# A change to a kernel

A Trainium2 kernel in raw Bass. Each change is traced through the code before it is run; then its result is given, and at the end why.

## The kernel

This version passes the check below. Parts that the changes do not touch are left out, as marked.

~~~python
from contextlib import ExitStack
import concourse.bass as bass
from concourse import mybir
P = 128
CH = 4
SRC = CH
NB = 8
REL = 16
PARTS = 3
LN_EPS = 1e-5
SKIP = 1 << 20
SLOTS = 4
PAIR = 2
ALU = mybir.AluOpType
ACT = mybir.ActivationFunctionType
F32 = mybir.dt.float32
BF16 = mybir.dt.bfloat16
I32 = mybir.dt.int32
U32 = mybir.dt.uint32
U8 = mybir.dt.uint8
AX_X = mybir.AxisListType.X
def need(eng, sem, count):
    if isinstance(count, int) and count <= 0:
        return
    eng.wait_ge(sem, count)
class Chain:
    def __init__(self, eng, sem):
        self.eng, self.sem, self.count, self.base = eng, sem, 0, 0
    def mark(self, ins):
        ins.then_inc(self.sem, 1)
        self.count += 1
        return self.count
    def need(self, at):
        self.eng.wait_ge(self.sem, self.base + at)
    def link(self, ins):
        self.need(self.mark(ins))
def run_steps(eng, plan, step, chain=None, marks=()):
    marks = list(marks)
    for first, last, looped in plan:
        if not looped:
            for s in range(first, last + 1):
                step(0, s)
            continue
        assert first % SLOTS == 0 and (last - first + 1) % SLOTS == 0
        loops = (last - first + 1) // SLOTS
        with eng.Fori(0, loops) as i:
            if chain:
                before, base, per_pass = chain.count, chain.base, marks.pop(0)
                chain.base = i * per_pass + base
            for c in range(first, first + SLOTS):
                step(i, c)
        if chain:
            assert chain.count - before == per_pass, ("marks in a pass", chain.count - before)
            chain.base = base + (loops - 1) * per_pass
def gnn_kernel(nc, x, src_cols, dst_cols, dst_next_cols, dst_rows, dst_prev_rows, type_line,
               weight_cols, pool_w, pool_b, ln_pool_g, ln_pool_b, final_w, final_b, ln_final_g, ln_final_b,
               coeff_raw, weight, comp, bias, out):
    N, D = x.shape
    TILES = src_cols.shape[1]
    EP = TILES * P
    ROWS = CH * P
    DENSE = -(-N // ROWS)
    TAIL = (N - (DENSE - 1) * ROWS) // CH
    EDGE = -(-TILES // CH)
    GROUPS = DENSE + EDGE
    LAST_TILES = TILES - (EDGE - 1) * CH
    PAIRS = TILES // PAIR
    assert DENSE == TILES and D == P and (N - (DENSE - 1) * ROWS) % CH == 0 and TILES % PAIR == 0
    LAST_A = GROUPS + 6
    LOOP_A = 2 * SLOTS
    LOOP_A_END = LOOP_A + (DENSE - 2 - LOOP_A) // SLOTS * SLOTS
    LOOP_E = -(-(DENSE + 7) // SLOTS) * SLOTS
    LOOP_E_END = LOOP_E + (GROUPS - 1 - LOOP_E) // SLOTS * SLOTS
    PLAN_A = [(0, LOOP_A - 1, False), (LOOP_A, LOOP_A_END - 1, True), (LOOP_A_END, LOOP_E - 1, False),
              (LOOP_E, LOOP_E_END - 1, True), (LOOP_E_END, LAST_A, False)]
    LAST_C = PAIRS + 3
    LOOP_C = 2 * SLOTS
    LOOP_C_END = LOOP_C + (PAIRS - 2 - LOOP_C) // SLOTS * SLOTS
    PLAN_C = [(0, LOOP_C - 1, False), (LOOP_C, LOOP_C_END - 1, True), (LOOP_C_END, LAST_C, False)]
    x1_table = nc.dram_tensor("x1_table", [N, D], F32).ap()
    mask_line = nc.dram_tensor("mask_line", [1, TILES * P], U8).ap()
    x_dst_table = nc.dram_tensor("x_dst_table", [P, TILES * D], F32).ap()
    with ExitStack() as ctx:
        def sb(name, shape, dt=F32):
            return ctx.enter_context(nc.sbuf_tensor(name, shape, dt))
        def sem(name):
            return ctx.enter_context(nc.semaphore(name))
# ... lines 88 to 107 left out
        idx = sb("idx", [P, SLOTS, CH], I32)
        same_next = sb("same_next", [P, TILES])
        e_scale = sb("e_scale", [P, TILES])
        e_weight = sb("e_weight", [P, TILES])
        inv_deg = sb("inv_deg", [P, TILES])
        same_prev = sb("same_prev", [P, EP], U8)
        onehot = sb("onehot", [PARTS * REL, EP], BF16)
        d_cur = sb("d_cur", [TILES, P], I32)
        d_prev = sb("d_prev", [TILES, P], I32)
        carry = sb("carry", [1, 3, P])
        carry_col = sb("carry_col", [TILES, 1])
        same_rows = sb("same_rows", [TILES, P], U8)
        rows = sb("rows", [P, SLOTS, CH + 1, D])
        x_dst = sb("x_dst", [P, SLOTS, D])
        xT = sb("xT", [P, 2, CH + 1, D])
        hp = sb("hp", [P, D])
        pooled = sb("pooled", [P, 2, D])
        work = sb("work", [P, 8 * CH, D])
        agg_now = sb("agg_now", [P, 2, CH, D])
        outb = sb("outb", [P, 2, CH, D])
        junk = sb("junk", [P, 2, CH, D], BF16)
        bn = sb("bn", [P, 2 * CH + 1, 6])
        st = sb("st", [P, 8, 3 * CH + 1])
        ysq = sb("ysq", [P, 2, CH])
        agg_all = sb("agg_all", [P, EDGE * CH, D])
        y_root = sb("y_root", [P, EDGE * CH * D])
        w_raw = y_root[:, 0:12 * D].rearrange("p (w d) -> p w d", w=12)
        zero = hp
        x1 = work[:, 0:2 * CH, :].rearrange("p (b c) d -> p b c d", b=2)
        x1T = work[:, 2 * CH:4 * CH, :].rearrange("p (b c) d -> p b c d", b=2)
        hn = work[:, 4 * CH:8 * CH, :].rearrange("p (b c) d -> p b c d", b=4)
        agg_line = agg_all[:, :, :].rearrange("p t d -> p (t d)")
        types = agg_line.bitcast(I32)
        biases, rest = outb[0:PARTS, 0, 0:3, :], outb[0:PARTS, 1, :, :]
        split = x1[0:PARTS, :, :, :].rearrange("p b c d -> p (b c d)").bitcast(BF16)
        seg = agg_now[0:TILES, :, :, :].rearrange("p b c d -> p (b c) d")
        prod = work[:, :, :].rearrange("p (b m t) d -> p b m t d", b=2, m=NB)
        sums = agg_now[:, 0, :, :].rearrange("p (b t) d -> p b t d", b=2)
        y_rows = agg_now[:, 1, :, :].rearrange("p (b t) d -> p b t d", b=2)
        ps = ctx.enter_context(nc.psum_tensor("ps", [P, 8, 512], F32))
        def banks(a, n):
            return ps[:, a:a + n, :].rearrange("p b n -> p (b n)")
        XT, H = banks(0, 2), [banks(2, 1), banks(3, 1)]
        HD, HG = H
        VT, HE, PT = banks(4, 1), ps[:, 5, 0:D], ps[:, 5, D:2 * D]
        Y = [banks(6, 1), banks(7, 1)]
        CB = [banks(0, 2), banks(2, 2)]
        GT, MT, ST = banks(4, 1), [banks(5, 1), banks(6, 1)], banks(7, 1)
        names = ("weights_in", "soft_in", "vectors_in", "bases_in", "rows_of_dst_in", "index_in", "edges_in", "mask_made", "mask_stored",
                 "masks_in", "types_in", "onehot", "const_ready", "ident_ready", "scat_ready",
                 "setup_dve", "bases_dve", "soft_dve", "soft_act", "pe_a", "act_a", "pe_b", "pe_bg", "pe_e", "dve_h", "dve_q", "act_q", "dve_m",
                 "dve_t", "dve_te", "pool_b", "pool_p", "dve_v", "act_x", "pe_c", "pe_cp", "act_c", "dve_scan", "pe_d",
                 "act_y", "act_o", "dve_own", "idx_ready", "deg_dve", "deg_pe", "c_own", "pe_g", "act_g",
                 "pe_cb", "dve_prod", "pe_m", "dve_y", "dve_sum", "pe_s", "dve_r", "act_r", "act_out")
        S = {n: sem(n) for n in names}
        def sems(name, n):
            return [sem(f"{name}{j}") for j in range(n)]
        rows_in, dst_in, src_in = sems("rows_in", SLOTS), sems("dst_in", SLOTS), sems("src_in", SLOTS)
        dst_stored = sems("dst_stored", SLOTS)
        x1_stored, x1_scattered, out_stored = sems("x1_stored", 2), sems("x1_scattered", 2), sems("out_stored", 2)
        x1_in, out_scattered = sems("x1_in", SLOTS), sems("out_scattered", SLOTS)
        full = (DENSE - 1) * ROWS
        x_groups, x1_groups, out_groups = (
            t[0:full, :].rearrange("(g p c) d -> g p (c d)", p=P, c=CH) for t in (x, x1_table, out))
        x_tail, x1_tail, out_tail = (t[full:N, :].rearrange("(p c) d -> p (c d)", c=CH) for t in (x, x1_table, out))
        W_TOP, W_BOT, W_POOL, W_ROOT, W_BASE, W_GAM = 0, 1, 2, 3, 4, 12
        GAM_F, BET_F, GAM_P, BET_P = 3, 4, 5, 6
        N_CONST = 6
        EARLY = (LOOP_E_END - DENSE) * CH * P
        RES, ROOT = CH + 1, 2 * CH + 1
        def cols(a, b):
            return slice(a * D, b * D)
        def is_group(c, k):
            return 0 <= c - k < GROUPS
        def is_dense(c, k):
            return 0 <= c - k < DENSE
        def is_tile(c, k):
            return 0 <= c - k < TILES
        def since(i, c, first, every):
            assert (c - first) % every == 0
            return SLOTS // every * i + (c - first) // every
        block = ctx.enter_context(nc.Block())
        @block.sync
        def _(sp):
            def load(i, c):
                g, slot = SLOTS * i + c, c % SLOTS
                flat = rows[:, slot, 0:CH, :].rearrange("p c d -> p (c d)")
                if c == DENSE - 1:
                    into, of = flat[0:TAIL], x_tail
                elif c < DENSE:
                    into, of = flat, x_groups[g]
                elif c == GROUPS - 1:
                    into, of = flat[:, 0:LAST_TILES * D], x_dst_table[:, (g - DENSE) * CH * D:TILES * D]
                else:
                    into, of = flat, x_dst_table[:, bass.ds((g - DENSE) * CH * D, CH * D)]
                sp.dma_start(into, of).then_inc(rows_in[slot], 16)
            for w, ap in ((W_TOP, final_w[0:D, :]), (W_POOL, pool_w), (W_BOT, final_w[D:2 * D, :]),
                          (W_ROOT, weight[NB])):
                sp.dma_start(w_raw[:, w, :], ap).then_inc(S["weights_in"], 16)
            sp.dma_start(vec_raw[:, 2, :], pool_b.broadcast_to([P, D])).then_inc(S["weights_in"], 16)
            load(0, 0)
            sp.dma_start(w_raw[:, W_BASE:W_BASE + NB, :], weight[0:NB].rearrange("b k n -> k b n")) \
                .then_inc(S["bases_in"], 16)
            def step(i, c):
                s = SLOTS * i + c
                b = c % 2
                if is_group(c, -1) and c + 1 < DENSE - 1:
                    need(sp, S["dve_v"], s - 2)
                    load(i, c + 1)
                if c == 0:
                    sp.wait_ge(S["mask_made"], 1)
                    sp.dma_start(mask_line.rearrange("o (t e) -> (o t) e", e=P), same_rows[:, :]).then_inc(S["mask_stored"], 16)
                    sp.wait_ge(S["mask_stored"], 16)
                    sp.dma_start(same_prev[:, :], mask_line.broadcast_to([P, EP])).then_inc(S["masks_in"], 16)
                if is_tile(c, 0):
                    slot = c % SLOTS
                    sp.wait_ge(dst_in[slot], 16 * since(i, c + SLOTS, slot, SLOTS))
                    sp.dma_start(x_dst_table[:, bass.ds(s * D, D)], x_dst[:, slot, :]).then_inc(dst_stored[slot], 16)
                if c + 1 in (DENSE, DENSE + 2):
                    for j in range(SLOTS):
                        sp.wait_ge(dst_stored[j], 16 * (len(range(j, TILES, SLOTS)) - (c + 1 == DENSE)))
                if is_group(c, -1) and c + 1 >= DENSE - 1:
                    need(sp, S["dve_v"], s - 2)
                    load(i, c + 1)
                if c == LOOP_E_END:
                    sp.wait_ge(S["act_a"], c)
                    sp.dma_start(types[0:PARTS * REL, 0:EARLY], type_line[:, 0:EARLY].broadcast_to([PARTS * REL, EARLY])) \
                        .then_inc(S["types_in"], 16)
                if c == GROUPS:
                    sp.wait_ge(S["act_a"], GROUPS)
                    sp.dma_start(types[0:PARTS * REL, EARLY:EP], type_line[:, EARLY:EP].broadcast_to([PARTS * REL, EP - EARLY])) \
                        .then_inc(S["types_in"], 16)
                if is_dense(c, 4):
                    sp.wait_ge(S["act_x"], s - 3)
                    b_ = x1[:, b, :, :].rearrange("p c d -> p (c d)")
                    tail = c - 4 == DENSE - 1
                    sp.dma_start(x1_tail if tail else x1_groups[s - 4], b_[0:TAIL] if tail else b_) \
                        .then_inc(x1_stored[b], 16)
                if is_dense(c, 7):
                    sp.wait_ge(S["act_o"], s - 6)
                    b_ = outb[:, b, :, :].rearrange("p c d -> p (c d)")
                    tail = c - 7 == DENSE - 1
                    sp.dma_start(out_tail if tail else out_groups[s - 7], b_[0:TAIL] if tail else b_) \
                        .then_inc(out_stored[b], 16)
            run_steps(sp, PLAN_A, step)
        @block.gpsimd
        def _(pool):
# ... lines 255 to 268 left out
            def fetch(*pairs):
                for to, of in pairs:
                    pool.tensor_copy(to, of).then_inc(S["idx_ready"], 1)
            def indirect(*args):
                pool.nop(nofuse=True)
                return pool.indirect_dma_start(*args, bounds_check=last_node, oob_is_err=False)
            def by(slot, n):
                return bass.IndirectOffsetOnAxis(ap=idx[:, slot, n:n + 1].bitcast(U32), axis=0)
            def gather(i, c):
                t, slot = SLOTS * i + c, c % SLOTS
                fetch((idx[:, slot, 0:1], src_i[:, bass.ds(t, 1)]), (idx[:, slot, 1:2], dst_i[:, bass.ds(t, 1)]))
                pool.wait_ge(S["idx_ready"], 2 * t + 2)
                indirect(rows[:, slot, SRC, :], None, x[:, :], by(slot, 0)).then_inc(src_in[slot], 16)
                indirect(x_dst[:, slot, :], None, x[:, :], by(slot, 1)).then_inc(dst_in[slot], 16)
            gather(0, 0)
            gather(0, 1)
            def step(i, c):
                s = SLOTS * i + c
                b = c % 2
                if c == 1:
                    pool.wait_ge(S["vectors_in"], 16 * 3)
                if is_tile(c, 1):
                    pool.wait_ge(S["dve_te"], s)
                    q = pooled[:, b, :]
                    pool.tensor_tensor(q, q, vec_raw[:, BET_P, :], ALU.add).then_inc(S["pool_p"], 1)
                if is_dense(c, 1):
                    pool.wait_ge(S["dve_t"], s)
                    h = hn[:, (c - 1) % SLOTS, :, :]
                    pool.tensor_tensor(h, h, vec_raw[:, BET_F:BET_F + 1, :].broadcast_to([P, CH, D]),
                                       ALU.add).then_inc(S["pool_b"], 1)
                if is_tile(c, -2):
                    slot = (c + 2) % SLOTS
                    need(pool, S["pe_a"], s - 1)
                    if c + 2 >= SLOTS:
                        pool.wait_ge(dst_stored[slot], 16 * since(i, c + 2, slot, SLOTS))
                    gather(i, c + 2)
                if is_group(c, 4) and not is_dense(c, 4):
                    n = LAST_TILES if c - 4 == GROUPS - 1 else CH
                    if c - 4 == DENSE:
                        pool.wait_ge(S["scat_ready"], 1)
                        for j in range(2):
                            pool.wait_ge(x1_stored[j], 16 * (DENSE // 2))
                    slot, d = c % SLOTS, s - 4 - DENSE
                    fetch((idx[:, slot, 0:n], scat_i[:, bass.ds(d * CH, n)]))
                    pool.wait_ge(S["idx_ready"], 2 * TILES + d + 1)
                    pool.wait_ge(S["act_x"], s - 3)
                    for m in range(n):
                        indirect(x1_table[:, :], by(slot, m), x1[:, b, m, :], None).then_inc(x1_scattered[b], 16)
# ... lines 317 to 323 left out
            FETCHED = 2 * TILES + EDGE
            def gather_x1(i, c):
                q, slot = SLOTS * i + c, c % SLOTS
                for n in range(PAIR):
                    indirect(rows[:, slot, n, :], None, x1_table[:, :], by(slot, n)).then_inc(x1_in[slot], 16)
            def fetch_pair(i, c):
                fetch((idx[:, c % SLOTS, 0:PAIR], src_i[:, bass.ds((SLOTS * i + c) * PAIR, PAIR)]))
            for c in range(2):
                fetch_pair(0, c)
                pool.wait_ge(S["idx_ready"], FETCHED + c + 1)
                gather_x1(0, c)
            def step_c(i, c):
# ... lines 336 to 344 left out
                if out_:
                    pool.wait_ge(S["act_out"], s - 3)
                    fetch((idx[:, slot, PAIR:2 * PAIR], scat_i[:, bass.ds((s - 4) * PAIR, PAIR)]))
                    new += 1
                pool.wait_ge(S["idx_ready"], FETCHED + fetched + new)
                if in_:
                    gather_x1(i, c + 2)
# ... lines 352 to 359 left out
        def _(pe):
            pe.wait_ge(S["ident_ready"], 1)
            pe.wait_ge(S["const_ready"], N_CONST)
            def step(i, c):
                s = SLOTS * i + c
                slot, b = c % SLOTS, c % 2
                def dense_products(bank, bias_row, w, edge):
                    pe.matmul(bank, ones3[:, :], bias3[:, bias_row, :], start=True, stop=False,
                              skip_group_check=True)
                    for m in range(CH):
                        last = pe.matmul(bank[:, cols(m, m + 1)], xT[:, 1 - b, m, :], w_cen[:, w, :],
                                         start=False, stop=not edge, skip_group_check=True)
                        if edge:
                            last = pe.matmul(bank[:, cols(m, m + 1)], agg_now[:, 1 - b, m, :],
                                             w_cen[:, W_BOT, :], start=False, stop=True, skip_group_check=True)
                    return last
                if c == 1:
                    pe.wait_ge(S["setup_dve"], 1)
                if is_dense(c, 1):
                    pe.wait_ge(S["act_a"], s)
                    need(pe, S["dve_h"], s - 1)
                    dense_products(HD, 0, W_TOP, False).then_inc(S["pe_b"], 1)
                elif is_group(c, 1):
                    pe.wait_ge(S["act_a"], s)
                    pe.wait_ge(S["dve_h"], DENSE)
                    pe.wait_ge(S["dve_t"], s - 2)
                    dense_products(H[1 - b], 0, W_TOP, True).then_inc(S["pe_b"], 1)
                if is_tile(c, 2):
                    pe.wait_ge(S["pool_p"], s - 1)
                    need(pe, S["dve_scan"], s - 2)
                    pe.transpose(PT, pooled[:, 1 - b, :], ident[:, :]).then_inc(S["pe_cp"], 1)
                if is_tile(c, 1):
                    pe.matmul(HE, xT[:, 1 - b, SRC, :], w_cen[:, W_POOL, :],
                              start=True, stop=True).then_inc(S["pe_e"], 1)
                if is_dense(c, 1):
                    need(pe, S["dve_t"], s - 1)
                    dense_products(HG, 2, W_GAM, False).then_inc(S["pe_bg"], 1)
                if is_group(c, 0):
                    need(pe, S["act_a"], s)
                    pe.wait_ge(rows_in[slot], 16 * since(i, c + SLOTS, slot, SLOTS))
                    if is_tile(c, 0):
                        pe.wait_ge(src_in[slot], 16 * since(i, c + SLOTS, slot, SLOTS))
                    for m in range(CH + 1 if is_tile(c, 0) else CH):
                        last = pe.transpose(XT[:, cols(m, m + 1)], rows[:, slot, m, :], ident[:, :])
                    last.then_inc(S["pe_a"], 1)
                if c == 5:
                    pe.wait_ge(S["deg_dve"], 4)
                if is_group(c, 5):
                    pe.wait_ge(S["act_x"], s - 4)
                    need(pe, S["act_c"], s - 5)
                    for m in range(CH):
                        last = pe.transpose(VT[:, cols(m, m + 1)], x1[:, 1 - b, m, :], ident[:, :])
                    last.then_inc(S["pe_c"], 1)
                if is_group(c, 6):
                    pe.wait_ge(S["act_c"], s - 5)
                    need(pe, S["act_o"], s - 7)
                    pe.matmul(Y[b], ones3[:, :], bias3[:, 1, :], start=True, stop=False, skip_group_check=True)
                    for m in range(CH):
                        last = pe.matmul(Y[b][:, cols(m, m + 1)], x1T[:, 1 - b, m, :], w_cen[:, W_ROOT, :],
                                         start=False, stop=True, skip_group_check=True)
                    last.then_inc(S["pe_d"], 1)
                if c in degree_products:
                    degree_products[c]()
            def ends():
                pe.wait_ge(S["deg_dve"], 1)
                pe.matmul(GT[0:1, 0:TILES], seg[:, 1, P - 1:P], ident[0:TILES, 0:TILES], start=True, stop=True)
                pe.matmul(GT[0:1, P:P + TILES], seg[:, 2, P - 1:P], ident[0:TILES, 0:TILES], start=True, stop=True) \
                    .then_inc(S["deg_pe"], 1)
            def carries():
                pe.wait_ge(S["deg_dve"], 2)
                pe.matmul(GT[0:TILES, 0:1], carry[0:1, 2, 0:TILES], one[0:1, 0:1], start=True, stop=True) \
                    .then_inc(S["deg_pe"], 1)
            def to_columns():
                pe.wait_ge(S["deg_dve"], 3)
                pe.transpose(GT[:, 0:TILES], seg[:, 4, :], ident[0:TILES, 0:TILES]).then_inc(S["deg_pe"], 1)
            degree_products = {0: ends, 1: carries, 2: to_columns}
            run_steps(pe, PLAN_A, step)
            pe.wait_ge(S["act_o"], GROUPS)
            pe.wait_ge(S["dve_scan"], TILES)
            pe.wait_ge(S["dve_t"], GROUPS)
            pe.wait_ge(S["onehot"], 2)
            def step_c(i, c):
# ... lines 442 to 451 left out
                if c < PAIRS:
                    need(pe, S["act_g"], s)
                    pe.wait_ge(x1_in[slot], 16 * PAIR * since(i, c + SLOTS, slot, SLOTS))
                    for n in range(PAIR):
                        last = pe.transpose(GT[:, cols(n, n + 1)], rows[:, slot, n, :], ident[:, :])
                    last.then_inc(S["pe_g"], 1)
                def coefficients(n):
                    if c < PAIRS:
                        need(pe, S["dve_prod"], PAIR * (s - 1) + n + 1)
                        for m in range(NB):
                            last = pe.matmul(CB[n][:, cols(m, m + 1)], comp_rep[:, m, :],
                                             onehot[:, bass.ds((s * PAIR + n) * P, P)], start=True, stop=True,
                                             skip_group_check=True)
                        last.then_inc(S["pe_cb"], 1)
                coefficients(0)
                if 0 <= c - 3 < PAIRS:
                    pe.wait_ge(S["dve_sum"], s - 2)
                    need(pe, S["dve_y"], s - 3)
                    for n in range(PAIR):
                        last = pe.transpose(ST[:, cols(n, n + 1)], sums[:, 1 - b, n, :], ident[:, :])
                    last.then_inc(S["pe_s"], 1)
                coefficients(1)
            run_steps(pe, PLAN_C, step_c)
        @block.scalar
        def _(act):
            for tile, ap in ((src_i, src_cols), (dst_i, dst_cols)):
                act.dma_start(tile[:, :], ap).then_inc(S["index_in"], 16)
            vectors = (final_b, bias, pool_b, ln_final_g, ln_final_b, ln_pool_g, ln_pool_b)
            for v in (0, 1, GAM_F):
                act.dma_start(vec_raw[:, v, :], vectors[v].broadcast_to([P, D])).then_inc(S["weights_in"], 16)
            act.dma_start(soft[:, 0:1], coeff_raw.broadcast_to([P, 1])).then_inc(S["soft_in"], 16)
            act.dma_start(e_weight[:, :], weight_cols).then_inc(S["soft_in"], 16)
            for v in (GAM_P, BET_P, BET_F):
                act.dma_start(vec_raw[:, v, :], vectors[v].broadcast_to([P, D])).then_inc(S["vectors_in"], 16)
            act.dma_start(dst_n[:, :], dst_next_cols).then_inc(S["edges_in"], 16)
            for k in range(PARTS):
                act.dma_start(comp_raw[k * REL:(k + 1) * REL, :], comp).then_inc(S["edges_in"], 16)
            act.wait_ge(S["soft_dve"], 1)
            nc.scalar.activation(soft[:, 2:3], soft[:, 1:2], ACT.Exp, scale=-1.0).then_inc(S["soft_act"], 1)
            act.wait_ge(S["soft_act"], 1)
            nc.scalar.activation(soft[:, 3:4], soft[:, 2:3], ACT.Ln, bias=1.0).then_inc(S["soft_act"], 1)
            nc.scalar.activation(soft[:, 6:7], soft[:, 2:3], ACT.Sqrt)
            def step(i, c):
                s = SLOTS * i + c
                b = c % 2
                if is_group(c, 0):
                    act.wait_ge(S["pe_a"], s + 1)
                    need(act, S["pe_b"], s - 1)
                    if is_dense(c, 2):
                        act.wait_ge(S["pe_bg"], s - 1)
                    n = CH + 1 if is_tile(c, 0) else CH
                    if not is_dense(c, 0):
                        act.wait_ge(S["dve_scan"], TILES - 2 if c < DENSE + 2 else TILES)
                        nc.scalar.copy(agg_now[:, b, :, :], agg_all[:, bass.ds((s - DENSE) * CH, CH), :])
                    nc.scalar.copy(xT[:, b, 0:n, :].rearrange("p c d -> p (c d)"), XT[:, cols(0, n)]) \
                        .then_inc(S["act_a"], 1)
                if 1 <= c <= GROUPS + 3:
                    act.wait_ge(S["dve_q"], s)
                    if is_group(c, 5):
                        act.wait_ge(S["act_x"], s - 4)
                    if is_group(c, 8):
                        act.wait_ge(S["act_o"], s - 7)
                    nc.scalar.activation(st[:, 7, :], st[:, 6, :], ACT.Sqrt).then_inc(S["act_q"], 1)
                if is_group(c, 5):
                    act.wait_ge(S["pe_c"], s - 4)
                    need(act, S["pe_d"], s - 6)
                    nc.scalar.copy(x1T[:, b, :, :].rearrange("p c d -> p (c d)"), VT).then_inc(S["act_c"], 1)
                if is_group(c, 4):
                    act.wait_ge(S["dve_m"], s - 3)
                    need(act, S["pe_c"], s - 5)
                    if is_dense(c, 6):
                        act.wait_ge(x1_stored[b], 16 * since(i, c, 4 + b, 2))
                    elif is_group(c, 6):
                        act.wait_ge(x1_scattered[b], 16 * CH * since(i, c, DENSE + 4 + (b + DENSE + 4) % 2, 2))
                    for m in range(CH):
                        last = nc.scalar.activation(x1[:, b, m, :], hn[:, (c - 4) % SLOTS, m, :], ACT.Identity,
                                                    bias=st[:, 3, m:m + 1], scale=st[:, 7, RES + m:RES + m + 1])
                    last.then_inc(S["act_x"], 1)
                if is_dense(c, 6):
                    act.wait_ge(S["pe_d"], s - 5)
                    need(act, S["dve_q"], s - 1)
                    for m in range(CH):
                        last = nc.scalar.activation(junk[:, b, m, :], Y[b][:, cols(m, m + 1)], ACT.Square,
                                                    accum_out=ysq[:, b, m:m + 1])
                    last.then_inc(S["act_y"], 1)
                if is_dense(c, 7):
                    act.wait_ge(S["act_q"], s)
                    if c >= 9:
                        act.wait_ge(out_stored[b], 16 * since(i, c, 8 - b, 2))
                    for m in range(CH):
                        last = nc.scalar.activation(outb[:, b, m, :], Y[1 - b][:, cols(m, m + 1)], ACT.Copy,
                                                    scale=st[:, 7, ROOT + m:ROOT + m + 1])
                    last.then_inc(S["act_o"], 1)
                elif is_group(c, 7):
                    act.wait_ge(S["pe_d"], s - 6)
                    nc.scalar.copy(y_root[:, bass.ds((s - 7 - DENSE) * CH * D, CH * D)], Y[1 - b]) \
                        .then_inc(S["act_o"], 1)
            run_steps(act, PLAN_A, step)
            def step_c(i, c):
                s = SLOTS * i + c
                b = c % 2
                if c < PAIRS:
                    act.wait_ge(S["pe_g"], s + 1)
                    need(act, S["dve_prod"], PAIR * (s - 1))
                    nc.scalar.copy(xT[:, b, 0:PAIR, :].rearrange("p c d -> p (c d)"), GT[:, 0:PAIR * D]) \
                        .then_inc(S["act_g"], 1)
                if 0 <= c - 4 < PAIRS:
                    act.wait_ge(S["dve_r"], s - 3)
                    need(act, S["act_out"], s - 4)
                    nc.scalar.activation(st[:, 7, 0:PAIR], st[:, 6, 0:PAIR], ACT.Sqrt).then_inc(S["act_r"], 1)
                    act.wait_ge(S["act_r"], s - 3)
                    if c >= 8:
                        act.wait_ge(out_scattered[c % SLOTS], 16 * PAIR * since(i, c, 4 + c % SLOTS, SLOTS))
                    for n in range(PAIR):
                        last = nc.scalar.activation(outb[:, b, PAIR * (c // 2 % 2) + n, :], y_rows[:, b, n, :],
                                                    ACT.Copy, scale=st[:, 7, n:n + 1])
                    last.then_inc(S["act_out"], 1)
            run_steps(act, PLAN_C, step_c)
        @block.vector
        def _(dve):
            own = Chain(dve, S["dve_own"])
            own.mark(dve.memset(bn[:, :, :], 0.0))
            own.mark(dve.memset(ysq[:, :, :], 0.0))
            own.mark(dve.memset(st[:, :, :], 0.0))
            def centre(to, of, mean):
                n = to.shape[1]
                own.link(dve.tensor_reduce(mean, of, AX_X, ALU.add))
                own.link(dve.tensor_scalar(mean, mean, 1.0 / D, None, ALU.mult))
                own.mark(dve.tensor_tensor(to, of, mean.unsqueeze(2).broadcast_to([P, n, D]), ALU.subtract))
# ... lines 581 to 588 left out
            def split3(value, parts, rem, masks, n):
                own.link(dve.tensor_copy(parts[0], value))
                own.link(dve.tensor_tensor(rem[0], value, parts[0], ALU.subtract))
                own.link(dve.tensor_copy(parts[1], rem[0]))
                own.link(dve.tensor_tensor(rem[1], rem[0], parts[1], ALU.subtract))
                own.link(dve.tensor_copy(parts[2], rem[1]))
                own.link(dve.tensor_scalar(rem[0], parts[0], masks[0:n, 0:1], None, ALU.mult))
                for k in range(1, PARTS):
                    own.link(dve.scalar_tensor_tensor(rem[0], parts[k], masks[0:n, k:k + 1], rem[0],
                                                      ALU.mult, ALU.add))
# ... lines 599 to 604 left out
            own.link(dve.memset(deg[:, 0:1], 0.0))
            dve.tensor_tensor_scan(pos, deg, deg, 0.0, ALU.mult, ALU.add).then_inc(S["deg_dve"], 1)
            dve.wait_ge(S["weights_in"], 16 * 8)
            dve.wait_ge(S["soft_in"], 16 * 2)
            own.link(dve.tensor_scalar(soft[:, 4:5], soft[:, 0:1], -1.0, None, ALU.mult))
            dve.tensor_tensor(soft[:, 1:2], soft[:, 0:1], soft[:, 4:5], ALU.max).then_inc(S["soft_dve"], 1)
            dve.wait_ge(S["ident_ready"], 1)
            own.mark(dve.tensor_tensor(w_raw[:, W_ROOT, :], w_raw[:, W_ROOT, :], ident[:, :], ALU.add))
            centre(vec_cen[:, :, :], vec_raw[:, 0:3, :], row_mean[:, 12:15])
            centre(w_cen[:, 0:W_BASE, :], w_raw[:, 0:W_BASE, :], row_mean[:, 0:W_BASE])
            own.link(dve.tensor_copy(biases[:, 0:2, :], vec_cen[0:PARTS, 0:2, :]))
            own.mark(dve.tensor_tensor(biases[:, 2, :], vec_cen[0:PARTS, 0, :], vec_raw[0:PARTS, GAM_F, :], ALU.mult))
            own.link(dve.tensor_tensor(w_cen[:, W_GAM, :], w_cen[:, W_TOP, :], vec_raw[:, GAM_F, :], ALU.mult))
            parts = [split[:, k * 3 * D:(k + 1) * 3 * D].rearrange("p (v d) -> p v d", v=3) for k in range(PARTS)]
            split3(biases, parts, [rest[:, 0:3, :], work[0:PARTS, 12:15, :]], part_mask[:, 0, :], PARTS)
            for v in range(3):
                last = dve.tensor_copy(bias3[:, v, :].rearrange("p (c d) -> p c d", c=CH),
                                       rest[:, v:v + 1, :].broadcast_to([PARTS, CH, D]))
                own.mark(last) if v < 2 else last.then_inc(S["setup_dve"], 1)
            dve.wait_ge(S["soft_act"], 2)
            own.link(dve.tensor_scalar(soft[:, 5:6], soft[:, 0:1], 0.0, soft[:, 3:4], ALU.max, ALU.add))
            own.link(dve.tensor_scalar(e_scale[:, :], e_weight[:, :], soft[:, 5:6], 1.0, ALU.mult, ALU.add))
            K3 = PARTS * REL
            def tile_ends():
                dve.wait_ge(S["deg_pe"], 1)
                own.mark(dve.tensor_scalar(carry[:, 0, 0:TILES], GT[0:1, 0:TILES], 1.0, None, ALU.add))
                own.link(dve.tensor_copy(carry[:, 1, 0:TILES], GT[0:1, P:P + TILES]))
                dve.tensor_tensor_scan(carry[:, 2, 1:TILES], carry[:, 1, 0:TILES - 1], carry[:, 0, 0:TILES - 1], 0.0,
                                       ALU.mult, ALU.add).then_inc(S["deg_dve"], 1)
            def inverse_degrees():
                dve.wait_ge(S["deg_pe"], 2)
                own.link(dve.tensor_copy(carry_col[:, :], GT[0:TILES, 0:1]))
                own.link(dve.scalar_tensor_tensor(pos, run, carry_col[:, 0:1], pos, ALU.mult, ALU.add))
                own.link(dve.tensor_scalar(deg, pos, 1.0, None, ALU.add))
                dve.reciprocal(seg[:, 4, :], deg).then_inc(S["deg_dve"], 1)
            def degree_columns():
                dve.wait_ge(S["deg_pe"], 3)
                dve.tensor_copy(inv_deg[:, :], GT[:, 0:TILES]).then_inc(S["deg_dve"], 1)
                dve.wait_ge(S["index_in"], 16 * 2)
                dve.wait_ge(S["edges_in"], 16 * (1 + PARTS))
                own.link(dve.tensor_tensor(same_next[:, :], dst_i[:, :], dst_n[:, :], ALU.is_equal))
                dve.scalar_tensor_tensor(scat_i[:, :], same_next[:, :], float(SKIP), dst_i[:, :],
                                         ALU.mult, ALU.add).then_inc(S["scat_ready"], 1)
            def bases():
                dve.wait_ge(S["bases_in"], 16)
                centre(w_cen[:, W_BASE:W_BASE + NB, :], w_raw[:, W_BASE:W_BASE + NB, :], row_mean[:, 4:4 + NB])
            def basis_coefficients():
                split3(comp_raw[:, :], [comp_split[:, k, :] for k in range(PARTS)],
                       [comp_rest[:, k, :] for k in range(2)], part_mask[:, 1, :], K3)
                own.link(dve.tensor_copy(comp_rep[:, :, :], comp_rest[:, 0, :].unsqueeze(2).broadcast_to([K3, NB, P])))
                own.link(dve.tensor_scalar(rel_id[:, :], part_mask[0:K3, 1, 1:2], -float(REL), part_id[0:K3, :],
                                           ALU.mult, ALU.add))
                own.link(dve.scalar_tensor_tensor(rel_id[:, :], part_mask[0:K3, 1, 2:3], -float(2 * REL),
                                                  rel_id[:, :], ALU.mult, ALU.add))
            def one_hot(a, z, loads):
                dve.wait_ge(S["types_in"], 16 * loads)
                dve.tensor_scalar(onehot[:, a:z], types[0:K3, a:z], rel_id[:, 0:1], None,
                                  ALU.is_equal).then_inc(S["onehot"], 1)
            beside = {0: tile_ends, 1: inverse_degrees, 2: degree_columns, GROUPS + 3: basis_coefficients}
            def moments(a, b):
                me, m2e, mo, m2o = (bn[:, a:b, k] for k in (1, 2, 4, 5))
                at = own.mark(dve.tensor_tensor(st[:, 0, a:b], me, mo, ALU.subtract))
                own.mark(dve.scalar_tensor_tensor(st[:, 1, a:b], m2e, D * LN_EPS, m2o, ALU.add, ALU.add))
                return at
            def spread(a, b):
                return own.mark(dve.scalar_tensor_tensor(st[:, 2, a:b], st[:, 0, a:b], 0.25, st[:, 0, a:b],
                                                         ALU.mult, ALU.mult))
            def variance(a, b):
                return own.mark(dve.scalar_tensor_tensor(st[:, 5, a:b], st[:, 1, a:b], 1.0 / D, st[:, 2, a:b],
                                                         ALU.mult, ALU.add))
            bases()
            dve.wait_ge(S["vectors_in"], 16 * 3)
            def step(i, c):
                s = SLOTS * i + c
                b = c % 2
                if is_group(c, 1):
                    dve.wait_ge(S["pe_b"], s)
                    bank = HD if is_dense(c, 1) else H[1 - b]
                    for m in range(CH):
                        last = own.mark(dve.bn_stats(bn[:, m, :], bank[:, cols(m, m + 1)])) if m < CH - 1 \
                            else dve.bn_stats(bn[:, m, :], bank[:, cols(m, m + 1)]).then_inc(S["dve_h"], 1)
                if is_tile(c, 1):
                    dve.wait_ge(S["pe_e"], s)
                    hp_at = own.mark(dve.scalar_tensor_tensor(hp[:, :], HE, e_scale[:, bass.ds(s - 1, 1)],
                                                              vec_cen[:, 2, :], ALU.mult, ALU.add))
                if is_tile(c, 2):
                    if c == 2:
                        dve.wait_ge(S["masks_in"], 16)
                    dve.wait_ge(S["pe_cp"], s - 1)
                    need(dve, S["dve_scan"], s - 2)
                    first = 0.0 if c == 2 else agg_line[:, bass.ds((s - 2) * P - 1, 1)]
                    dve.tensor_tensor_scan(agg_line[:, bass.ds((s - 2) * P, P)], same_prev[:, bass.ds((s - 2) * P, P)],
                                           PT, first, ALU.mult, ALU.max).then_inc(S["dve_scan"], 1)
                if is_tile(c, 1):
                    own.need(hp_at)
                    own.mark(dve.bn_stats(bn[:, SRC, :], hp[:, :]))
                def residual_stats(a, z):
                    if is_group(c, 3):
                        if a == 0:
                            own.need(before_residual)
                            dve.wait_ge(S["dve_v"], s - 2)
                        for m in range(a, z):
                            own.mark(dve.bn_stats(bn[:, RES + m, :], hn[:, (c - 3) % SLOTS, m, :]))
                if 1 <= c <= GROUPS + 3:
                    own.need(own.count)
                    if is_group(c, 1):
                        dve.wait_ge(S["dve_h"], s)
                    at = moments(0, ROOT)
                    if is_group(c, 4):
                        need(dve, S["dve_m"], s - 4)
                        own.mark(dve.tensor_tensor(st[:, 3, RES:ROOT], bn[:, RES:ROOT, 1], bn[:, RES:ROOT, 4],
                                                   ALU.add))
                    before_residual = own.count
                    own.need(at)
                    at = spread(0, ROOT)
                    if is_dense(c, 7):
                        dve.wait_ge(S["act_y"], s - 6)
                        own.mark(dve.tensor_scalar(st[:, 5, ROOT:ROOT + CH], ysq[:, 1 - b, :], 1.0 / D, LN_EPS,
                                                   ALU.mult, ALU.add))
                    residual_stats(0, 1)
                    own.need(at)
                    at = variance(0, ROOT)
                    residual_stats(1, 2)
                    own.need(at)
                    n = ROOT + CH if is_dense(c, 7) else ROOT
                    dve.reciprocal(st[:, 6, 0:n], st[:, 5, 0:n]).then_inc(S["dve_q"], 1)
                if is_group(c, 2) and not is_dense(c, 2):
                    h = hn[:, (c - 2) % SLOTS, :, :]
                    dve.wait_ge(S["dve_t"], s - 1)
                    beta_at = own.mark(dve.tensor_tensor(
                        h, h, vec_raw[:, BET_F:BET_F + 1, :].broadcast_to([P, CH, D]), ALU.add))
                residual_stats(2, CH)
                if 1 <= c <= GROUPS + 3:
                    dve.wait_ge(S["act_q"], s)
                if is_group(c, 4):
                    dve.scalar_tensor_tensor(st[:, 3, 0:CH], st[:, 3, RES:ROOT], -0.5, st[:, 7, RES:ROOT],
                                             ALU.mult, ALU.mult).then_inc(S["dve_m"], 1)
                if is_tile(c, 1):
                    need(dve, S["pe_cp"], s - 2)
                    dve.scalar_tensor_tensor(pooled[:, b, :], hp[:, :], st[:, 7, SRC:SRC + 1],
                                             vec_raw[:, GAM_P, :], ALU.mult, ALU.mult).then_inc(S["dve_te"], 1)
                if is_group(c, 2):
                    if is_dense(c, 2):
                        dve.wait_ge(S["pool_b"], s - 1)
                    else:
                        own.need(beta_at)
                    h = hn[:, (c - 2) % SLOTS, :, :].rearrange("p c d -> p (c d)")
                    dve.scalar_tensor_tensor(
                        h, h, 0.0, rows[:, (c - 2) % SLOTS, 0:CH, :].rearrange("p c d -> p (c d)"),
                        ALU.max, ALU.add).then_inc(S["dve_v"], 1)
                if is_group(c, 1):
                    need(dve, S["act_x"], s - 4)
                    if is_dense(c, 1):
                        dve.wait_ge(S["pe_bg"], s)
                        last = dve.tensor_tensor(
                            hn[:, (c - 1) % SLOTS, :, :], HG.rearrange("p (c d) -> p c d", c=CH),
                            st[:, 7, 0:CH].unsqueeze(2).broadcast_to([P, CH, D]), ALU.mult)
                    for m in range(0 if is_dense(c, 1) else CH):
                        last = dve.scalar_tensor_tensor(hn[:, (c - 1) % SLOTS, m, :], H[1 - b][:, cols(m, m + 1)],
                                                        st[:, 7, m:m + 1], vec_raw[:, GAM_F, :],
                                                        ALU.mult, ALU.mult)
                        if m < CH - 1:
                            own.mark(last)
                    last.then_inc(S["dve_t"], 1)
                if c in beside:
                    beside[c]()
            run_steps(dve, PLAN_A, step, own, (SLOTS * 15, SLOTS * 16))
            one_hot(0, EARLY, 1)
            one_hot(EARLY, EP, 2)
            own = Chain(dve, S["c_own"])
            def step_c(i, c):
                s = SLOTS * i + c
                b = c % 2
                last_pair = 0 <= c - 4 < PAIRS
                def product(n):
                    if 0 <= c - 1 < PAIRS:
                        dve.wait_ge(S["pe_cb"], PAIR * (s - 1) + n + 1)
                        if n == 0:
                            dve.wait_ge(S["act_g"], s)
                            need(dve, S["pe_m"], s - 3)
                        dve.tensor_tensor(prod[:, 1 - b, :, n, :], CB[n].rearrange("p (m d) -> p m d", m=NB),
                                          xT[:, 1 - b, n:n + 1, :].broadcast_to([P, NB, D]), ALU.mult) \
                           .then_inc(S["dve_prod"], 1)
                if last_pair:
                    dve.wait_ge(S["pe_s"], s - 3)
                    need(dve, S["act_out"], s - 5)
                    for n in range(PAIR):
                        t = (s - 4) * PAIR + n
                        last = dve.scalar_tensor_tensor(y_rows[:, b, n, :], ST[:, cols(n, n + 1)],
                                                        inv_deg[:, bass.ds(t, 1)], y_root[:, bass.ds(t * D, D)],
                                                        ALU.mult, ALU.add)
                    last.then_inc(S["dve_y"], 1)
                    dve.wait_ge(S["dve_y"], s - 3)
                    for n in range(PAIR):
                        at = own.mark(dve.bn_stats(bn[:, n, :], y_rows[:, b, n, :]))
                product(0)
                if last_pair:
                    own.need(at)
                    at = moments(0, PAIR)
                if 0 <= c - 3 < PAIRS:
                    dve.wait_ge(S["pe_m"], s - 2)
                    need(dve, S["pe_s"], s - 4)
                    need(dve, S["dve_sum"], s - 3)
                    first = 0.0 if c == 3 else sums[:, b, PAIR - 1, D - 1:D]
                    dve.tensor_tensor_scan(sums[:, 1 - b, :, :].rearrange("p t d -> p (t d)"),
                                           same_prev[:, bass.ds((s - 3) * PAIR * P, PAIR * P)],
                                           MT[1 - b][:, 0:PAIR * D], first, ALU.mult, ALU.add) \
                       .then_inc(S["dve_sum"], 1)
                if last_pair:
                    own.need(at)
                    at = spread(0, PAIR)
                product(1)
                if last_pair:
                    own.need(at)
                    own.need(variance(0, PAIR))
                    need(dve, S["act_r"], s - 4)
                    dve.reciprocal(st[:, 6, 0:PAIR], st[:, 5, 0:PAIR]).then_inc(S["dve_r"], 1)
            run_steps(dve, PLAN_C, step_c, own, (SLOTS * 6,))
def kernel(x, src, dst, edge_type_16, edge_weight, L0_gnn_pool_w, L0_gnn_pool_b, L0_gnn_ln_pool_g,
           L0_gnn_ln_pool_b, L0_gnn_final_w, L0_gnn_final_b, L0_gnn_ln_final_g, L0_gnn_ln_final_b,
# ... lines 825 to 829 left out
    N, E = x.shape[0], src.shape[0]
    tiles = -(-E // P)
    def line(a, fill, extra=0):
        return np.concatenate([a, np.full(tiles * P + extra - E, fill, a.dtype)])
    def by_tile(a):
        return np.ascontiguousarray(a.reshape(tiles, P).T)
    dst_ext = line(dst, N, 1)
    arrays = {
# ... lines 838 to 852 left out
    for name, a in arrays.items():
# ... lines 854 to 856 left out
        aps[name] = nc.dram_tensor(f"in_{name}", a.shape, mybir.dt.from_np(a.dtype), kind="ExternalInput").ap()
    aps["out"] = nc.dram_tensor("out_rows", x.shape, F32, kind="ExternalOutput").ap()
# ... lines 859 to 862 left out
~~~

## The check

Each version is built for the chip and then run in the instruction-level simulator with its race detector on. The run must end, and the outputs must be finite and agree with the reference within bounds. A version can fail by a data race, a semaphore race, a deadlock, NaN or inf, wrong values, a read of memory that it has not written, or a refusal by the build. The simulator fills memory that was never written with NaN and refuses most reads of bytes that still belong to an earlier tile.

## Change 1, to the kernel above

~~~diff
--- before.py
+++ after.py
@@ -129,6 +129,7 @@
         bn = sb("bn", [P, 2 * CH + 1, 6])
         st = sb("st", [P, 8, 3 * CH + 1])
         ysq = sb("ysq", [P, 2, CH])
+        hsq = sb("hsq", [P, 2, CH])
         agg_all = sb("agg_all", [P, EDGE * CH, D])
         y_root = sb("y_root", [P, EDGE * CH * D])
         w_raw = y_root[:, 0:12 * D].rearrange("p (w d) -> p w d", w=12)
@@ -157,7 +158,7 @@
                  "masks_in", "types_in", "onehot", "const_ready", "ident_ready", "scat_ready",
                  "setup_dve", "bases_dve", "soft_dve", "soft_act", "pe_a", "act_a", "pe_b", "pe_bg", "pe_e", "dve_h", "dve_q", "act_q", "dve_m",
                  "dve_t", "dve_te", "pool_b", "pool_p", "dve_v", "act_x", "pe_c", "pe_cp", "act_c", "dve_scan", "pe_d",
-                 "act_y", "act_o", "dve_own", "idx_ready", "deg_dve", "deg_pe", "c_own", "pe_g", "act_g",
+                 "act_y", "act_h", "act_o", "dve_own", "idx_ready", "deg_dve", "deg_pe", "c_own", "pe_g", "act_g",
                  "pe_cb", "dve_prod", "pe_m", "dve_y", "dve_sum", "pe_s", "dve_r", "act_r", "act_out")
         S = {n: sem(n) for n in names}
         def sems(name, n):
@@ -181,6 +182,8 @@
             return 0 <= c - k < GROUPS
         def is_dense(c, k):
             return 0 <= c - k < DENSE
+        def squares(c):
+            return CH if is_group(c, 1) and c >= LOOP_E else 0
         def is_tile(c, k):
             return 0 <= c - k < TILES
         def since(i, c, first, every):
@@ -494,6 +497,12 @@
             def step(i, c):
                 s = SLOTS * i + c
                 b = c % 2
+                if squares(c):
+                    act.wait_ge(S["pe_b"], s)
+                    for m in range(squares(c)):
+                        last = nc.scalar.activation(junk[:, b, m, :], H[1 - b][:, cols(m, m + 1)], ACT.Square,
+                                                    accum_out=hsq[:, b, m:m + 1])
+                    last.then_inc(S["act_h"], 1)
                 if is_group(c, 0):
                     act.wait_ge(S["pe_a"], s + 1)
                     need(act, S["pe_b"], s - 1)
@@ -680,7 +689,7 @@
                 if is_group(c, 1):
                     dve.wait_ge(S["pe_b"], s)
                     bank = HD if is_dense(c, 1) else H[1 - b]
-                    for m in range(CH):
+                    for m in range(squares(c), CH):
                         last = own.mark(dve.bn_stats(bn[:, m, :], bank[:, cols(m, m + 1)])) if m < CH - 1 \
                             else dve.bn_stats(bn[:, m, :], bank[:, cols(m, m + 1)]).then_inc(S["dve_h"], 1)
                 if is_tile(c, 1):
@@ -709,21 +718,26 @@
                     own.need(own.count)
                     if is_group(c, 1):
                         dve.wait_ge(S["dve_h"], s)
-                    at = moments(0, ROOT)
+                    first = squares(c)
+                    at = moments(first, ROOT)
                     if is_group(c, 4):
                         need(dve, S["dve_m"], s - 4)
                         own.mark(dve.tensor_tensor(st[:, 3, RES:ROOT], bn[:, RES:ROOT, 1], bn[:, RES:ROOT, 4],
                                                    ALU.add))
                     before_residual = own.count
                     own.need(at)
-                    at = spread(0, ROOT)
+                    at = spread(first, ROOT)
+                    if first:
+                        dve.wait_ge(S["act_h"], s - LOOP_E + 1)
+                        own.mark(dve.tensor_scalar(st[:, 5, 0:first], hsq[:, b, 0:first], 1.0 / D, LN_EPS,
+                                                   ALU.mult, ALU.add))
                     if is_dense(c, 7):
                         dve.wait_ge(S["act_y"], s - 6)
                         own.mark(dve.tensor_scalar(st[:, 5, ROOT:ROOT + CH], ysq[:, 1 - b, :], 1.0 / D, LN_EPS,
                                                    ALU.mult, ALU.add))
                     residual_stats(0, 1)
                     own.need(at)
-                    at = variance(0, ROOT)
+                    at = variance(first, ROOT)
                     residual_stats(1, 2)
                     own.need(at)
                     n = ROOT + CH if is_dense(c, 7) else ROOT
@@ -768,7 +782,7 @@
                     last.then_inc(S["dve_t"], 1)
                 if c in beside:
                     beside[c]()
-            run_steps(dve, PLAN_A, step, own, (SLOTS * 15, SLOTS * 16))
+            run_steps(dve, PLAN_A, step, own, (SLOTS * 15, SLOTS * 14))
             one_hot(0, EARLY, 1)
             one_hot(EARLY, EP, 2)
             own = Chain(dve, S["c_own"])
~~~

### Trace

1. The hunks in order.
   - Buffer: `hsq`, [P, 2, CH] F32 in SBUF, is added.
   - Semaphore: `act_h` is added to `names`.
   - Helper: `squares(c)` gives CH = 4 when `is_group(c, 1) and c >= LOOP_E`, otherwise 0.
   - Scalar `step`: a new first block waits on `pe_b`, squares the four slices of `H[1 - b]` (PSUM bank 2 or 3) into `junk`, accumulates into `hsq[:, b]`, and increments `act_h`.
   - Vector `step`, `bn_stats` loop: the range becomes `range(squares(c), CH)`. The loop touches `bn[:, 0:4]`, `H` and `dve_h`.
   - Vector `step`, statistics: `moments`, `spread` and `variance` start at `first`. A wait on `act_h` and a `tensor_scalar` from `hsq` to `st[:, 5, 0:first]` are added.
   - `run_steps`: the second marks constant goes from `SLOTS * 16` to `SLOTS * 14`.

2. `hsq` and `act_h`. The buffer costs 2 * 4 * 4 = 32 bytes per partition. One more semaphore joins the named ones and about 30 in the `sems` lists, under the 256 on the core, of which some are reserved. Neither growth is large.

3. `squares`. The sizes N and E are not printed, so take a sample that meets the printed assertions: DENSE = TILES = 80.
   - EDGE = 20 and GROUPS = 100.
   - LOOP_E = ceil(87/4)*4 = 88.
   - LOOP_E_END = 88 + (99 - 88)//4*4 = 96.
   - `squares` is 0 for c = 0..87 and 4 for c = 88..100.
   - In the looped part, c is 88..91 with i = 0, 1, so s runs 88..95. The unrolled rest covers 96..100.

4. Does the assertion on marks in a pass stop the build? For c in 88..91, `is_dense(c, 7)` is false (c - 7 >= 81) and `is_tile(c, 1)` is false.
   - Old count per step: 3 `bn_stats` marks, 2 in `moments`, 1 for `st[:, 3]`, 1 `spread`, 4 `residual_stats`, 1 `variance`, 1 for beta, 3 in the last loop. The sum is 16, the old constant.
   - New count: the 3 `bn_stats` marks go and 1 `tensor_scalar` mark comes, giving 14.
   - `assert chain.count - before == per_pass` sees 56 = 4 * 14, so the assertion holds.

5. New Scalar block at c = 88, b = 0. `act.wait_ge(S["pe_b"], s)` asks for 88. The tensor engine increments `pe_b` once per group step from c = 1, so step 88 brings it to 88, and the product is complete before ACT reads bank 3 (`H[1]`). The fp32 PSUM source, SBUF outputs and Square function match the existing `ysq` form in operand kinds.
   - Who writes `hsq` before it is read? The four activations write `hsq[:, 0, 0:4]` on all 128 partitions.
   - Does a missing memset matter? `ysq` is reused every second step without being cleared, and each result is used as one row's sum, so the accumulator output replaces its old value.
   - `junk[:, b]` was last used by the dense squares, at c = 85 at the latest. The vector engine waited on `act_y` at c = 86 before its `dve_q`, which ACT waited on, so the reuse is ordered.

6. PSUM conflict on bank 3. The Trainium skill says ACT and DVE reading the same bank and quadrant at once raise an error. With `bn_stats` gone at c = 88, the remaining vector reader is the scaling into `hn`, placed after `dve.wait_ge(S["act_q"], s)`. That follows `dve_q`, whose reciprocal comes after `dve.wait_ge(S["act_h"], s - LOOP_E + 1)`. At s = 88 that wait asks for 1, which the first square block posts; at s = 96 it asks for 9, and at s = 100 for 13. Those counts match, provided the vector engine reaches them.

7. The removed `bn_stats` carried an increment: `else dve.bn_stats(bn[:, m, :], bank[:, cols(m, m + 1)]).then_inc(S["dve_h"], 1)`. Which waits go with it? There are three printed:
   - PE, dense: `need(pe, S["dve_h"], s - 1)`, only for c <= 80.
   - PE, edge: `pe.wait_ge(S["dve_h"], DENSE)`, asking for 80, which the early steps supply.
   - DVE, in the statistics block: `if is_group(c, 1): dve.wait_ge(S["dve_h"], s)`, unchanged and not limited to steps with `bn_stats`.

8. Is the third wait still met? The increments by hand:
   - c = 1: `range(0, 4)` runs, m = 3 increments, value 1; the wait asks for 1.
   - c = 87: value 87; the wait asks for 87.
   - c = 88: `range(4, 4)` is empty, so nothing increments. `is_group(88, 1)` is true (87 < 100), so the vector engine waits for 88 while the value is 87.
   
   No later step supplies it: `squares(c)` is 4 through c = 100, and above that `is_group(c, 1)` is false. The printed code holds no other increment of `dve_h`. Some Vector lines are left out (581 to 588, 599 to 604), and they are not guessed at; the passing waits match one increment per step.

   In symbols, the value stops at LOOP_E - 1 and the wait asks for LOOP_E, whatever DENSE is.

9. What follows at c = 88. The vector engine is held before `moments`, so `dve_q` stays at 87. ACT's `act.wait_ge(S["dve_q"], s)` asks for 88 at this step and never returns. `dve_t` also stops at 87, so PE at c = 90 is stopped at `pe.wait_ge(S["dve_t"], s - 2)`, if not earlier. The sync and gpsimd queues run dry on `dve_v` and `act_x`. Nothing in the printed code can raise `dve_h` any more.

10. Remaining places, briefly. The `tensor_scalar` writes `st[:, 5, 0:4]`, while `variance(4, ROOT)` writes `st[:, 5, 4:9]`, so they do not overlap. The reciprocal follows `own.need(at)` with `at` from `variance`, marked after the `tensor_scalar`, so a wait on it covers both. The weights and bias for this bank are centred (`w_cen`, `vec_cen`), so the sum of squares over D is the variance for rows fed through them. The value side raises no finding.

11. Weighing. The `dve_h` wait at the first step of the second loop is certain on every schedule and comes before any result of the new statistics is used. The accesses before it (the bank 3 read, `junk`, `hsq`) are ordered, and the build assertion holds. The forecast is that the vector engine stops for ever at step LOOP_E, one increment short, and the other engines stop behind it.

Verdict before the run: it deadlocks (chance of passing: 3 in 100).

### Result

The version deadlocked.

~~~text
DeadlockException: Deadlock detected!
simulate(): machine quiescent with 7 timeline(s) still parked — deadlock:
  The program has branches, so an instruction said to be still to come may never run.
  Core 0: DVE is stuck at I-5354 (TensorTensor, kernel.py:675): dve_h (Sem124) is 107 and must be >= 108. Everything found on this core that adds to it has run; DVE I-5308 (BNStats, kernel.py:694) is the last in program order.
  Core 0: PE is stuck at I-2068 (EventSemaphore, just before kernel.py:414): act_x (Sem133) is 104 and must be >= 105. ACT I-3719 (Activation, kernel.py:536) would add 1, but comes 11 instructions after I-3692, where ACT is stuck; 10 more instructions would add to it.
  Core 0: SP is stuck at I-6430 (FusedRegOps, just before kernel.py:206): dve_v (Sem132) is 106 and must be >= 107. DVE I-5395 (TensorScalarPtr, kernel.py:766) would add 1, but comes 22 instructions after I-5354, where DVE is stuck; 8 more instructions would add to it.
  Core 0: ACT is stuck at I-3692 (RegisterAlu, just before kernel.py:523): dve_q (Sem125) is 107 and must be >= 108. DVE I-5383 (Reciprocal, kernel.py:744) would add 1, but comes 15 instructions after I-5354, where DVE is stuck; 10 more instructions would add to it.
  Core 0: PL is stuck at I-716 (EventSemaphore, just before kernel.py:277): act_x (Sem133) is 104 and must be >= 105. ACT I-3719 (Activation, kernel.py:536) would add 1, but comes 11 instructions after I-3692, where ACT is stuck; 10 more instructions would add to it.
~~~

## Trying a fix

Step 8 holds: here LOOP_E is 108, and DVE's own line shows `dve_h` at 107 with 108 needed, all its increments run. ACT's `dve_q` wait is the one of step 9. The repair must limit the `dve_h` wait to steps that still run `bn_stats`.

~~~diff
--- before.py
+++ after.py
@@ -717,5 +717,5 @@
                 if 1 <= c <= GROUPS + 3:
                     own.need(own.count)
-                    if is_group(c, 1):
+                    if is_group(c, 1) and not squares(c):
                         dve.wait_ge(S["dve_h"], s)
                     first = squares(c)
~~~

Steps with squares read no fresh `bn[:, 0:CH]`, so they need no `dve_h`; their data come through `act_h`. PE asks `dve_h` only for DENSE. Marks stay at 14 per step. The new risk is what the deadlock hid: reuse of bank H, `hsq` and `junk`. PE's wait on `dve_t` at s - 2 follows the `act_h` wait, and `variance` is marked after the `tensor_scalar`, so those look ordered. The risk is small. Chance of passing: 91 in 100.

The patched version passed the check.

The patched version passed, so each wait is met and the check found no race or wrong value; it was not run on a chip. The patch cures the fault and keeps the whole change; no bank read loses its order. The forecast's "PE asks `dve_h` only for DENSE" holds for edge steps only: dense steps also have `need(pe, S["dve_h"], s - 1)`, which their `bn_stats` still meet. Nor must the repair limit the wait: an increment of `dve_h` by another instruction of the step, placed before the wait, would also meet it.

## Why change 1 failed

The deciding rule, from the code, is that a wait for at least a count needs that many increments posted. Before the change the fourth `bn_stats` ran in every group step and met the wait of that step. From step `LOOP_E` on, `range(squares(c), CH)` is empty and nothing posts the count that the wait still asks for. The wait guards nothing there: `moments(first, ROOT)` no longer reads `bn[:, 0:4]`, and `own.need(own.count)` still covers the marked writes.

A chip would hang as well (not run): the Trainium skill's page on debugging hangs lists unsatisfiable semaphore waits as a cause.

The trace in hindsight. The forecast was right. Steps 7 and 8 decided it: they listed the three `dve_h` waits and found `range(4, 4)` empty where `s` is still demanded. The sample in step 3 (DENSE 80, `LOOP_E` 88) was an assumption. The run has `LOOP_E` 108, so DENSE is 98 or 100, and the symbolic form of step 8 carries over.

In step 9, PE "if not earlier" was needed: PE stops a step sooner than its `dve_t` wait, in step 109, on `act_x`. Step 5 inferred from `ysq` that the accumulator output replaces its old value; the patched version keeps `hsq` in that form, which agrees in the simulator. That version also passed with the 14 marks and the bank 3 reads.

To carry over. When a change empties or shortens a loop whose last instruction carries a semaphore increment, list every wait on that semaphore and check that each still asks only for counts that get posted, including the wait on the same engine.
